# A change to a kernel

A Trainium2 kernel in raw Bass. Each change is traced through the code before it is run; then its result is given, and at the end why.

## The kernel

This version passes the check below. Parts that the changes do not touch are left out, as marked.

~~~python
from contextlib import ExitStack
import concourse.bass as bass
from concourse import mybir
F32 = mybir.dt.float32
F32R = mybir.dt.float32r
U32 = mybir.dt.uint32
ALU = mybir.AluOpType
ACT = mybir.ActivationFunctionType
AX = mybir.AxisListType
P = 128
HEAD = 4
EPS = 1e-5
GROUPS, PER_GROUP = 4, 4
TOP_GROUPS, TOP_K = 2, 4
ROUTED_SCALE = 2.5
SHARED = 2
BLOCK = 512
TILES = BLOCK // P
NEAR_ZERO = 2.0 ** -24
def macaron_kernel(nc, x, Wqkv_w, Wqkv_b, gn_w, gn_b, out_w, out_b, router_w, bias,
                   gate_w, up_w, down_w, sh_gate_w, sh_up_w, sh_down_w, out):
    BATCH, SEQ, D = x.shape
    E = router_w.shape[0]
    UNITS = SHARED + E
    PAIR = 2 * UNITS
    BT = SEQ // P
    NBLK = BATCH * SEQ // BLOCK
# ... lines 28 to 39 stand in the diff
    ATT_OPS = 20
    assert D == P and BT * P == SEQ and NBLK == 2 * BATCH and E == GROUPS * PER_GROUP
    x_v = x.rearrange("b (p j) d -> b p j d", j=BT)
    out_v = out.rearrange("b (p h j) d -> b h p j d", h=2, j=TILES)
    ctx = ExitStack()
    with ctx:
        def sb(name, shape, dt=F32):
            return ctx.enter_context(nc.sbuf_tensor(name, shape, dt))
        def pb(name):
            return ctx.enter_context(nc.psum_tensor(name, [P, 512], F32))
        def sem(name):
            return ctx.enter_context(nc.semaphore(name))
        X = sb("X", [P, BATCH * BT, P])
# ... lines 53 to 58 stand in the diff
        SU = sb("SU", [P, SUS, BLOCK])
        A = sb("A", [P, SLOTS, BLOCK])
        A_hi = sb("A_hi", [P, SLOTS, BLOCK], F32R)
        A_lo = sb("A_lo", [P, SLOTS, BLOCK], F32R)
        CB = sb("CB", [P, E, BLOCK])
# ... lines 64 to 88 left out
        masked = sb("masked", [P, TILES, E])
        top8 = sb("top8", [P, TILES, 8])
        idx8 = sb("idx8", [P, TILES, 8], U32)
        hot = sb("hot", [P, TILES, E, TOP_K])
        emask = sb("emask", [P, TILES, E])
# ... lines 94 to 111 stand in the diff
        Wv_in = sb("Wv_in", [P, P])
        Wo_in = sb("Wo_in", [P, P])
        WkT = sb("WkT", [P, P])
        WvT = sb("WvT", [P, P])
        WoT = sb("WoT", [P, P])
        bk = sb("bk", [P, 1])
        bvb = sb("bvb", [P, P])
        bob = sb("bob", [P, P])
        gw = sb("gw", [P, 1])
        gb = sb("gb", [P, 1])
# ... lines 122 to 127 left out
        XA = sb("XA", [P, BT, P + 1])
        XAT = sb("XAT", [P, BT, P])
# ... lines 130 to 132 left out
        P1 = sb("P1", [P, P])
# ... lines 134 to 136 left out
        Mf = sb("Mf", [P, P])
# ... lines 138 to 148 left out
        gsc1 = sb("gsc1", [P, 1])
        gms = sb("gms", [P, 1])
        gsh = sb("gsh", [P, 1])
        z1 = sb("z1", [P, 1])
# ... lines 153 to 159 stand in the diff
        prepP = pb("prepP")
        backP = pb("backP")
        attP = pb("attP")
        combT = nc.dram_tensor("combT", [STEPS, E, BLOCK], F32, kind="Internal").ap()
        x_first, x_rest = sem("x_first"), sem("x_rest")
        w_in = [sem(f"w_in{i}") for i in range(1 + E // ESEM)]
        router_in, small_in = sem("router_in"), sem("small_in")
        const_seq = sem("const_seq")
        w_hi_done, w_lo_done = sem("w_hi_done"), sem("w_lo_done")
        setup_psum, setup_sb = sem("setup_psum"), sem("setup_sb")
        gate_done, up_done, down_done = sem("gate_done"), sem("up_done"), sem("down_done")
        silu_done, mul_done = sem("silu_done"), sem("mul_done")
        weighted, pool_weighted = sem("weighted"), sem("pool_weighted")
        high_done, low_done = sem("high_done"), sem("low_done")
# ... lines 174 to 184 stand in the diff
        att_pe = sem("att_pe")
        att_act = sem("att_act")
        xa_ready = sem("xa_ready")
        attended = sem("attended")
# ... lines 189 to 196 left out
        def _(sp):
# ... lines 198 to 206 left out
            for g in range(E // ESEM):
                for i, w in enumerate((gate_w, up_w, down_w)):
                    sp.dma_start(W_in[:, SHARED + g * ESEM:SHARED + (g + 1) * ESEM, i, :],
                                 w[g * ESEM:(g + 1) * ESEM].rearrange("e k m -> k e m")
                                 ).then_inc(w_in[1 + g], 16)
                if g == 0:
# ... lines 213 to 229 stand in the diff
                dst = out_v[bass.ds(blk // 2, 1), bass.ds(blk % 2, 1)]
                sp.dma_start(dst.rearrange("b h p j d -> (b h p) j d"),
                             X[:, bass.ds(blk * TILES, TILES), :]).then_inc(stored, 16)
            spread_weights(0, True)
            with sp.Fori(1, NBLK + 1) as t:
# ... lines 235 to 241 left out
        def _(pool):
            def split_low(unit):
                pool.wait_ge(w_hi_done, unit + 1)
                pool.tensor_tensor(W_lo[:, unit, :, :], W_in[:, unit, :, :],
                                   W_hi[:, unit, :, :].bitcast(F32),
                                   ALU.subtract).then_inc(w_lo_done, 1)
            def split_activations(n, slot):
                pool.wait_ge(high_done, n + 1)
                pool.tensor_tensor(A_lo[:, slot, :], A[:, slot, :], A_hi[:, slot, :].bitcast(F32),
                                   ALU.subtract).then_inc(low_done, 1)
            def step_rstd(t):
                pool.wait_ge(stats_seq, 4 * (t + 1))
                pool.tensor_tensor(rstd[:, :], vareps[:, :], half[:, 0:TILES],
# ... lines 255 to 260 stand in the diff
            pool.wait_ge(const_seq, 3)
            pool.affine_select(out=ident[:, :], in_=ident[:, :], compare_op=ALU.not_equal, fill=1.0,
                               base=0, pattern=[[-1, P]], channel_multiplier=1).then_inc(const_seq, 1)
            step_rstd(0)
            pool.memset(before[:, :, :, :], 1.0).then_inc(const_seq, 1)
            pool.memset(XA[:, :, :], 1.0).then_inc(const_seq, 1)
# ... lines 267 to 275 left out
            pool.affine_select(out=heads, in_=heads, compare_op=ALU.is_ge, fill=0.0, base=0,
                               pattern=[[-HEAD, P // HEAD], [0, HEAD]],
                               channel_multiplier=1).then_inc(const_seq, 1)
            pool.wait_ge(const_seq, 11)
            pool.affine_select(out=heads, in_=heads, compare_op=ALU.is_ge, fill=0.0, base=HEAD - 1,
                               pattern=[[HEAD, P // HEAD], [0, HEAD]],
                               channel_multiplier=-1).then_inc(const_seq, 1)
            def pair(p, first, attention, last):
# ... lines 284 to 318 stand in the diff
        @block.tensor
        def _(pe):
            def product(dst, hi_w, lo_w, hi_x, lo_x, start, stop):
                pe.matmul(dst, hi_w, hi_x, start=start, stop=False)
                pe.matmul(dst, lo_w, hi_x, start=False, stop=False)
                return pe.matmul(dst, hi_w, lo_x, start=False, stop=stop)
            def down(n, u, t):
# ... lines 326 to 329 left out
                product(yP[:, :], W_hi[:, w, 2, :], W_lo[:, w, 2, :], A_hi[:, u % SLOTS, :],
                        A_lo[:, u % SLOTS, :], w == 0, w == UNITS - 1).then_inc(down_done, 1)
            def transpose_back(t):
                pe.wait_ge(y_copied, t + 1)
                for j in range(TILES):
# ... lines 335 to 414 stand in the diff
                    if u < PAIR:
                        if first and u < UNITS:
                            pe.wait_ge(w_lo_done, u + 1)
                        if w == 0:
                            pe.wait_ge(xt_lo_ready, t0 + s + 1)
                        for i, (dst, done, left) in enumerate(((gateP[u % 2], gate_done, silu_done),
                                                               (upP[u % 2], up_done, mul_done))):
                            if not (first and u < 2):
                                pe.wait_ge(left, n + u - 1)
                            product(dst[:, :], W_hi[:, w, i, :], W_lo[:, w, i, :], XT_hi[:, s, :],
# ... lines 425 to 439 stand in the diff
                        attention_stage(u, p - ATT0)
            pe.wait_ge(const_seq, IDENT_AT)
# ... lines 442 to 458 stand in the diff
        def _(act):
            def split_high(unit):
                if unit == 0:
                    act.wait_ge(w_in[0], 48)
                if unit >= SHARED and (unit - SHARED) % ESEM == 0:
                    act.wait_ge(w_in[1 + (unit - SHARED) // ESEM], 48)
                act.copy(W_hi[:, unit, :, :], W_in[:, unit, :, :]).then_inc(w_hi_done, 1)
# ... lines 466 to 474 stand in the diff
                ins.then_inc(xn_ready, 1)
            def next_high(t, q):
                act.wait_ge(xt_done, t + 1)
                act.copy(XT_hi[:, q, :], prepP[:, :]).then_inc(xt_hi_ready, 1)
            def route_silu(t):
                act.wait_ge(route_seq, ROUTE_OPS * t + 3)
                act.activation(sil[:, :, :], lg[:, :, :], ACT.Silu).then_inc(silu_route, 1)
            def copy_weights(t):
# ... lines 483 to 511 stand in the diff
                n, t0 = PAIR * p, 2 * p
                for u in range(PAIR + (LAG + 1 if last else 0)):
                    w, s = u % UNITS, u // UNITS
                    if w == LAG and not (first and s == 0):
                        copy_y(t0 + s - 1)
                    if u < PAIR:
                        act.wait_ge(gate_done, n + u + 1)
# ... lines 519 to 526 stand in the diff
                            act.wait_ge(mul_done, n + v + 1)
                        else:
                            act.wait_ge(*weighted_by(t0 + v // UNITS, v % UNITS))
# ... lines 530 to 541 stand in the diff
                        if w == 17:
# ... lines 543 to 576 stand in the diff
        def _(dve):
            def merge_stats(seq, base, halves, nmean_out, var_out, tmp):
                dve.wait_ge(seq, base + 1)
                dve.tensor_tensor(tmp[:, 0, :], halves[:, :, 1], halves[:, :, 4], ALU.add)
# ... lines 581 to 588 left out
                dve.tensor_tensor(var_out, tmp[:, 3, :], tmp[:, 4, :], ALU.add).then_inc(seq, 1)
            def stats(t, blk):
                for j in range(TILES):
                    ins = dve.bn_stats(bst[:, j, :], X[:, bass.ds(blk * TILES + j, 1), :]
# ... lines 593 to 602 stand in the diff
                sel4 = sel[:, :, :].rearrange("p t (g i) -> p (t g) i", i=PER_GROUP)
                if part == 0:
                    dve.wait_ge(logits_done, t + 1)
                    flat = prepP[:, 0:TILES * E]
# ... lines 607 to 677 left out
                if part == 7:
# ... lines 679 to 684 left out
                    dve.tensor_reduce(wsum[:, :], wsel[:, :, :], AX.X, ALU.add).then_inc(norm_seq, 1)
                    dve.wait_ge(norm_seq, 3 * t + 1)
                    dve.tensor_scalar(wsum[:, :], wsum[:, :], 1e-20, None, ALU.add).then_inc(norm_seq, 1)
                    dve.wait_ge(norm_seq, 3 * t + 2)
# ... lines 689 to 695 stand in the diff
                xb = X[:, bass.ds(blk * TILES, TILES), :].rearrange("p j d -> p (j d)")
                dve.scalar_tensor_tensor(xb, backP[:, :], 0.5, xb, ALU.mult,
# ... lines 698 to 721 stand in the diff
                                             ALU.mult, ALU.add)
                    dve.scalar_tensor_tensor(rv[:, :], bvb[:, :], float(SEQ), attP[:, P:2 * P],
# ... lines 724 to 730 stand in the diff
                    dve.wait_ge(att_seq, v + 9)
                    dve.tensor_tensor(Mm[:, :], Mf[:, :], blk1[:, :], ALU.mult).then_inc(att_seq, 1)
                if u == 25:
                    dve.wait_ge(att_pe, 12 * b + 7)
                    dve.wait_ge(att_act, 6 * b + 5)
# ... lines 736 to 742 stand in the diff
                    dve.tensor_copy(gmean[:, :], attP[:, 2 * P:2 * P + 1])
                    dve.tensor_tensor(dev[:, :], chmean[:, :], attP[:, 2 * P:2 * P + 1],
                                      ALU.subtract).then_inc(att_seq, 1)
# ... lines 746 to 756 stand in the diff
                    dve.tensor_tensor(gms[:, :], gmean[:, :], gsc1[:, :], ALU.mult)
                    dve.tensor_scalar(ATs[:, :], AT[:, 0:P], gsc1[:, :], None, ALU.mult).then_inc(att_seq, 1)
                    dve.wait_ge(att_seq, v + 17)
                    dve.tensor_tensor(gsh[:, :], gb[:, :], gms[:, :], ALU.subtract).then_inc(att_seq, 1)
                    dve.wait_ge(att_seq, v + 18)
                    dve.scalar_tensor_tensor(z1[:, :], AT[:, P:P + 1], gsc1[:, :], gsh[:, :],
# ... lines 763 to 792 stand in the diff
                                  ALU.mult).then_inc(weighted, 1)
            def pair(p, first, attention, last):
                n, t0 = PAIR * p, 2 * p
                for u in range(PAIR):
                    w, s = u % UNITS, u // UNITS
                    if w in (13, 14) and not (last and s == 1):
                        dve.wait_ge(route_seq, ROUTE_OPS * (t0 + s + 1) + (21 if w == 13 else 22))
                    if not (first and u == 0):
                        weight(p, u - 1, first)
                    dve.wait_ge(silu_done, n + u + 1)
                    dve.wait_ge(up_done, n + u + 1)
                    if w < SHARED:
                        if not (first and u < SLOTS):
                            dve.wait_ge(low_done, n + u + 1 - SLOTS)
                        dst = A[:, u % SLOTS, :]
                    else:
                        if (w - SUS) in POOL_WEIGHTED:
# ... lines 810 to 816 stand in the diff
                        if w == 0:
                            if first and s == 0:
                                dve.wait_ge(x_rest, 16 * BATCH)
# ... lines 820 to 848 stand in the diff
            residual(STEPS - 1, NBLK - 1)
_INS = ["L0_attn_x", "L0_attn_Wqkv_w", "L0_attn_Wqkv_b", "L0_attn_gn_w", "L0_attn_gn_b",
        "L0_attn_out_w", "L0_attn_out_b", "L0_ffn_router_w", "L0_ffn_bias", "L0_ffn_gate_w",
# ... lines 852 to 871 left out
~~~

## The check

Each version is built for the chip and then run in the instruction-level simulator with its race detector on. The run must end, and the outputs must be finite and agree with the reference within bounds. A version can fail by a data race, a semaphore race, a deadlock, NaN or inf, wrong values, a read of memory that it has not written, or a refusal by the build. The simulator fills memory that was never written with NaN and refuses most reads of bytes that still belong to an earlier tile.

## Change 1, to the kernel above

~~~diff
--- before.py
+++ after.py
@@ -28,12 +28,14 @@
     STEPS = 2 * NBLK
     PAIRS = STEPS // 2
     LAST = PAIRS - 1
-    ATT0, ATT1 = 1, BATCH + 1
+    ATT0, ATT1 = 2, BATCH + 2
     LAG = 4
     SUS = 3
     SLOTS = 4
     POOL_WEIGHTED = (9, 11, 13, 15)
     ESEM = 4
+    CSEM = 2
+    AHEAD = 8
     ROUTE_OPS = 27
     IDENT_AT = 4
     CONSTS = 12
@@ -53,6 +55,7 @@
         W_in = sb("W_in", [P, UNITS, 3, P])
         W_hi = sb("W_hi", [P, UNITS, 3, P], F32R)
         W_lo = sb("W_lo", [P, UNITS, 3, P], F32R)
+        XT = sb("XT", [P, BLOCK])
         XT_hi = sb("XT_hi", [P, 2, BLOCK], F32R)
         XT_lo = sb("XT_lo", [P, 2, BLOCK], F32R)
         S = sb("S", [P, 2, BLOCK])
@@ -94,18 +97,18 @@
         wsel = sb("wsel", [P, TILES, E])
         wsum = sb("wsum", [P, TILES])
         wrec = sb("wrec", [P, TILES])
-        comb = sb("comb", [P, TILES, E])
-        CT = sb("CT", [E, BLOCK])
+        comb = sb("comb", [P, E, TILES])
+        CT = sb("CT", [E * TILES, P])
         ones = sb("ones", [P, P])
         ident = sb("ident", [P, P])
+        warm = sb("warm", [P, 1])
         half = sb("half", [P, BT])
         before = sb("before", [P, TILES, GROUPS, GROUPS])
         enum = sb("enum", [P, TILES, E, TOP_K])
         blk1 = sb("blk1", [P, P])
         blkm = sb("blkm", [P, P])
         R_in = sb("R_in", [E, P])
-        RT_hi = sb("RT_hi", [P, E], F32R)
-        RT_lo = sb("RT_lo", [P, E], F32R)
+        RT = sb("RT", [P, E])
         ebias = sb("ebias", [P, TILES, E])
         Wq = sb("Wq", [P, P + 1])
         Wk_in = sb("Wk_in", [P, P])
@@ -153,7 +156,7 @@
         zb = sb("zb", [P, P])
         ATs = sb("ATs", [P, P])
         Bm = sb("Bm", [P, P])
-        brow = sb("brow", [P, P])
+        brow = Mf
         gateP = [pb("gateP0"), pb("gateP1")]
         upP = [pb("upP0"), pb("upP1")]
         yP = pb("yP")
@@ -174,11 +177,12 @@
         y_copied, y_back, x_updated = sem("y_copied"), sem("y_back"), sem("x_updated")
         stats_seq, rstd_ready, xn_ready = sem("stats_seq"), sem("rstd_ready"), sem("xn_ready")
         xt_done, xt_hi_ready, xt_lo_ready = sem("xt_done"), sem("xt_hi_ready"), sem("xt_lo_ready")
+        xt_ready = sem("xt_ready")
         logits_done, silu_route, route_seq = sem("logits_done"), sem("silu_route"), sem("route_seq")
         norm_seq = sem("norm_seq")
         z_ready, row_added = sem("z_ready"), sem("row_added")
         ct_done, ct_ready, ct_stored = sem("ct_done"), sem("ct_ready"), sem("ct_stored")
-        cb_in = [sem(f"cb_in{i}") for i in range(E // ESEM)]
+        cb_in = [sem(f"cb_in{i}") for i in range(E // CSEM)]
         stored = sem("stored")
         att_seq = sem("att_seq")
         att_pow = sem("att_pow")
@@ -213,17 +217,28 @@
                     sp.dma_start(X[:, TILES:BT, :], x_v[0][:, TILES:BT, :]).then_inc(x_rest, 16)
             for b in range(1, BATCH):
                 sp.dma_start(X[:, b * BT:(b + 1) * BT, :], x_v[b]).then_inc(x_rest, 16)
+            for dst, src in ((Wq[:, 0:P], Wqkv_w[0:P]),
+                             (Wq[:, P:P + 1], Wqkv_b[0:P].unsqueeze(1)),
+                             (Wk_in[:, :], Wqkv_w[P:2 * P]),
+                             (Wv_in[:, :], Wqkv_w[2 * P:3 * P]),
+                             (Wo_in[:, :], out_w),
+                             (bk[:, :], Wqkv_b[P:2 * P].unsqueeze(1)),
+                             (gw[:, :], gn_w.unsqueeze(1)),
+                             (gb[:, :], gn_b.unsqueeze(1)),
+                             (bvb[:, :], Wqkv_b[2 * P:3 * P].unsqueeze(0).broadcast_to([P, P])),
+                             (bob[:, :], out_b.unsqueeze(0).broadcast_to([P, P]))):
+                sp.dma_start(dst, src).then_inc(small_in, 16)
             def spread_weights(t, first):
                 sp.wait_ge(ct_ready, t + 1)
-                sp.dma_start(combT[bass.ds(t, 1)].rearrange("o e n -> (o e) n"),
+                sp.dma_start(combT[bass.ds(t, 1)].rearrange("o e (j p) -> (o e j) p", p=P),
                              CT[:, :]).then_inc(ct_stored, 16)
                 sp.wait_ge(ct_stored, 16 * (t + 1))
-                for g in range(E // ESEM):
+                for g in range(E // CSEM):
                     if not first:
-                        sp.wait_ge(high_done, UNITS * (t - 1) + SHARED + (g + 1) * ESEM)
-                    src = combT[bass.ds(t, 1), g * ESEM:(g + 1) * ESEM, :]
-                    sp.dma_start(CB[:, g * ESEM:(g + 1) * ESEM, :],
-                                 src.broadcast_to([P, ESEM, BLOCK])).then_inc(cb_in[g], 16)
+                        sp.wait_ge(high_done, UNITS * (t - 1) + SHARED + (g + 1) * CSEM)
+                    src = combT[bass.ds(t, 1), g * CSEM:(g + 1) * CSEM, :]
+                    sp.dma_start(CB[:, g * CSEM:(g + 1) * CSEM, :],
+                                 src.broadcast_to([P, CSEM, BLOCK])).then_inc(cb_in[g], 16)
             def store(t):
                 sp.wait_ge(x_updated, t + 1)
                 blk = t - NBLK
@@ -255,6 +270,11 @@
                                    ALU.pow).then_inc(rstd_ready, 1)
                 pool.wait_ge(rstd_ready, 2 * t + 1)
                 pool.tensor_tensor(shift[:, :], nmean[:, :], rstd[:, :], ALU.mult).then_inc(rstd_ready, 1)
+            def next_low(t, q):
+                pool.wait_ge(xt_ready, t + 1)
+                pool.wait_ge(xt_hi_ready, t + 1)
+                pool.tensor_tensor(XT_lo[:, q, :], XT[:, :], XT_hi[:, q, :].bitcast(F32),
+                                   ALU.subtract).then_inc(xt_lo_ready, 1)
             pool.memset(ident[:, :], 0.0).then_inc(const_seq, 1)
             pool.memset(half[:, :], -0.5).then_inc(const_seq, 1)
             pool.memset(ones[:, :], 1.0).then_inc(const_seq, 1)
@@ -284,35 +304,40 @@
                 n = PAIR * p
                 for u in range(PAIR):
                     w, s = u % UNITS, u // UNITS
-                    if first and u + LAG < UNITS:
-                        split_low(u + LAG)
+                    if first and u + AHEAD < UNITS:
+                        split_low(u + AHEAD)
                     if w in POOL_WEIGHTED:
                         pool.wait_ge(mul_done, n + u + 1)
                         pool.wait_ge(low_done, n + u + 1 - SLOTS)
-                        pool.wait_ge(cb_in[(w - SHARED) // ESEM], 16 * (2 * p + s + 1))
+                        pool.wait_ge(cb_in[(w - SHARED) // CSEM], 16 * (2 * p + s + 1))
                         pool.tensor_tensor(A[:, u % SLOTS, :], SU[:, u % SUS, :], CB[:, w - SHARED, :],
                                            ALU.mult).then_inc(pool_weighted, 1)
                     if w == 1 and not (last and s == 1):
                         step_rstd(2 * p + s + 1)
-                    if attention and u == 10:
+                    if w == 7 and not (last and s == 1):
+                        next_low(2 * p + s + 1, (s + 1) % 2)
+                    if attention and u == 5:
                         pool.wait_ge(att_seq, ATT_OPS * (p - ATT0) + 4)
                         pool.tensor_tensor(arstd[:, :], avar[:, :], half[:, :],
                                            ALU.pow).then_inc(att_pow, 1)
                         pool.wait_ge(att_pow, 3 * (p - ATT0) + 1)
                         pool.tensor_tensor(ashift[:, :], anmean[:, :], arstd[:, :],
                                            ALU.mult).then_inc(att_pow, 1)
-                    if attention and u == 28:
+                    if attention and u == 30:
                         pool.wait_ge(att_seq, ATT_OPS * (p - ATT0) + 15)
                         pool.tensor_tensor(grstd[:, :], gvar[:, :], half[:, 0:1],
                                            ALU.pow).then_inc(att_pow, 1)
                     if not (first and u == 0):
                         split_activations(n + u - 1, (u - 1) % SLOTS)
-            for unit in range(LAG):
+            next_low(0, 0)
+            for unit in range(AHEAD):
                 split_low(unit)
             pair(0, True, False, False)
+            for p in range(1, ATT0):
+                pair(p, False, False, False)
             with pool.Fori(ATT0, ATT1) as p:
                 pair(p, False, True, False)
-            with pool.Fori(ATT1, LAST) as p:
+            for p in range(ATT1, LAST):
                 pair(p, False, False, False)
             pair(LAST, False, False, True)
             split_activations(PAIR * PAIRS - 1, (PAIR - 1) % SLOTS)
@@ -335,80 +360,78 @@
                     mm = pe.transpose(backP[:, j * P:(j + 1) * P], YT[:, j * P:(j + 1) * P], ident[:, :])
                 mm.then_inc(y_back, 1)
             def transpose_next(t):
-                pe.wait_ge(xn_ready, t + 1)
+                pe.wait_ge(xn_ready, 2 * (t + 1))
                 for j in range(TILES):
                     mm = pe.transpose(prepP[:, j * P:(j + 1) * P], XN[:, j, :], ident[:, :])
                 mm.then_inc(xt_done, 1)
-            def logits(t, q):
-                pe.wait_ge(xt_lo_ready, t + 1)
+            def logits(t):
+                pe.wait_ge(xt_hi_ready, t + 1)
+                pe.wait_ge(xt_ready, t + 1)
                 for j in range(TILES):
-                    hi, lo = XT_hi[:, q, j * P:(j + 1) * P], XT_lo[:, q, j * P:(j + 1) * P]
-                    mm = product(prepP[:, j * E:(j + 1) * E], hi, lo, RT_hi[:, :], RT_lo[:, :], True, True)
+                    mm = pe.matmul(prepP[:, j * E:(j + 1) * E], XT[:, j * P:(j + 1) * P], RT[:, :],
+                                   start=True, stop=True)
                 mm.then_inc(logits_done, 1)
             def transpose_weights(t):
                 pe.wait_ge(route_seq, ROUTE_OPS * (t + 1))
-                for j in range(TILES):
-                    mm = pe.transpose(prepP[0:E, j * P:(j + 1) * P], comb[:, j, :], ident[:, :])
-                mm.then_inc(ct_done, 1)
+                pe.transpose(prepP[0:E * TILES, 0:P], comb[:, :, :].rearrange("p e j -> p (e j)"),
+                             ident[:, :]).then_inc(ct_done, 1)
             def attention_stage(u, b):
                 v = ATT_OPS * b
-                if u in (12, 14):
-                    g = (u - 12) // 2
-                    if g == 0:
-                        pe.wait_ge(xa_ready, b + 1)
-                    else:
-                        pe.wait_ge(att_act, 6 * b + 1)
-                    for j in range(TILES):
-                        mm = pe.transpose(attP[:, j * P:(j + 1) * P], XA[:, g * TILES + j, 0:P], ident[:, :])
-                    mm.then_inc(att_pe, 1)
-                if u == 16:
-                    pe.wait_ge(att_act, 6 * b + 2)
+                if u == 12:
+                    pe.wait_ge(xa_ready, b + 1)
                     for j in range(BT):
                         mm = pe.matmul(attP[:, 0:P + 1], XA[:, j, 0:P], XA[:, j, :],
                                        start=(j == 0), stop=(j == BT - 1))
                     mm.then_inc(att_pe, 1)
-                if u == 18:
-                    pe.wait_ge(att_act, 6 * b + 3)
+                if u in (12, 15):
+                    g = (u - 12) // 3
+                    if g == 0:
+                        pe.wait_ge(x_updated, 2 * (b + ATT0))
+                    else:
+                        pe.wait_ge(att_act, 6 * b + 2)
+                    for j in range(TILES):
+                        mm = pe.transpose(backP[:, j * P:(j + 1) * P], XA[:, g * TILES + j, 0:P], ident[:, :])
+                    mm.then_inc(att_pe, 1)
+                if u == 17:
+                    pe.wait_ge(att_act, 6 * b + 1)
                     pe.wait_ge(att_seq, v + 5)
                     pe.matmul(attP[:, 0:P], GS[:, 0:P], WvT[:, :], start=True, stop=True)
                     pe.matmul(attP[:, P:2 * P], s_row[:, :], WvT[:, :], start=True, stop=True)
                     pe.matmul(attP[:, 2 * P:3 * P], s_row[:, :], ident[:, :],
                               start=True, stop=True).then_inc(att_pe, 1)
-                if u == 20:
+                if u == 19:
                     pe.wait_ge(att_seq, v + 8)
                     pe.matmul(attP[:, 0:P], WkT[:, :], P1[:, :], start=True, stop=True).then_inc(att_pe, 1)
-                if u == 22:
+                if u == 21:
                     pe.wait_ge(att_seq, v + 10)
                     pe.matmul(attP[:, 0:P + 1], Mm[:, :], Wq[:, :], start=True, stop=True)
                     pe.matmul(attP[:, 2 * P:3 * P], Wq[:, 0:P], Mm[:, :],
                               start=True, stop=True).then_inc(att_pe, 1)
-                if u == 24:
+                if u == 23:
                     pe.wait_ge(att_act, 6 * b + 5)
                     pe.matmul(attP[:, 0:P + 1], Am[:, :], Gc[:, :], start=True, stop=True).then_inc(att_pe, 1)
                 if u == 26:
                     pe.wait_ge(att_seq, v + 12)
                     pe.matmul(attP[:, 2 * P:2 * P + 1], blkm[:, :], chmean[:, :],
                               start=True, stop=True).then_inc(att_pe, 1)
-                if u == 27:
+                if u == 28:
                     pe.wait_ge(att_seq, v + 14)
                     pe.matmul(attP[:, 3 * P:3 * P + 1], blkm[:, :], dev2[:, :],
                               start=True, stop=True).then_inc(att_pe, 1)
-                if u == 29:
+                if u == 32:
                     pe.wait_ge(att_seq, v + 19)
                     pe.matmul(attP[:, 0:P], ATs[:, :], WoT[:, :], start=True, stop=True)
                     pe.matmul(attP[:, P:2 * P], zb[:, :], WoT[:, :], start=True, stop=True).then_inc(att_pe, 1)
-                if u in (31, 33):
-                    g = (u - 31) // 2
-                    if g == 0:
-                        pe.wait_ge(att_act, 6 * b + 6)
-                        pe.wait_ge(att_seq, v + 20)
-                    else:
-                        pe.wait_ge(attended, 2 * b + 1)
-                    for j in range(TILES):
-                        mm = pe.matmul(attP[:, j * P:(j + 1) * P], XAT[:, g * TILES + j, :], Bm[:, :],
-                                       start=True, stop=True)
-                    mm.then_inc(att_pe, 1)
-            def pair(p, first, attention, last):
+                if u == 34:
+                    pe.wait_ge(att_act, 6 * b + 6)
+                    pe.wait_ge(att_seq, v + 20)
+                    pe.wait_ge(x_updated, 2 * (b + ATT0) + 1)
+                    for g, bank in enumerate((attP, backP)):
+                        for j in range(TILES):
+                            mm = pe.matmul(bank[:, j * P:(j + 1) * P], XAT[:, g * TILES + j, :], Bm[:, :],
+                                           start=True, stop=True)
+                        mm.then_inc(att_pe, 1)
+            def pair(p, first, attention, last, after=False):
                 n, t0 = PAIR * p, 2 * p
                 for u in range(PAIR + (LAG if last else 0)):
                     w, s = u % UNITS, u // UNITS
@@ -425,15 +448,19 @@
                                     XT_lo[:, s, :], True, True).then_inc(done, 1)
                     if not (first and u < LAG):
                         down(n, u - LAG, t0 + (u - LAG) // UNITS)
-                    if w == 5 and not (first and s == 0):
+                    if w == 6 and not (first and s == 0):
+                        if attention and s == 1:
+                            pe.wait_ge(att_act, 6 * (p - ATT0) + 3)
+                        if s == 0 and after:
+                            pe.wait_ge(attended, 2 * (p - ATT0 + 1))
                         transpose_back(t0 + s - 1)
-                    if first and u == 2:
+                    if first and u == 1:
                         transpose_weights(0)
                     if not (last and s >= 1):
-                        if w == 4:
+                        if w == 5:
                             transpose_next(t0 + s + 1)
                         if w == 7:
-                            logits(t0 + s + 1, (s + 1) % 2)
+                            logits(t0 + s + 1)
                         if w == 16:
                             transpose_weights(t0 + s + 1)
                     if attention:
@@ -442,17 +469,19 @@
             pe.wait_ge(router_in, 32)
             pe.transpose(attP[:, 3 * P:3 * P + E], R_in[:, :], ident[0:E, 0:E]).then_inc(setup_psum, 1)
             transpose_next(0)
-            pe.wait_ge(setup_sb, 2)
-            logits(0, 0)
+            pe.wait_ge(setup_sb, 1)
+            logits(0)
             pe.wait_ge(small_in, 16 * 10)
             for i, w in enumerate((Wk_in, Wv_in, Wo_in)):
                 mm = pe.transpose(attP[:, i * P:(i + 1) * P], w[:, :], ident[:, :])
             mm.then_inc(setup_psum, 1)
             pair(0, True, False, False)
+            for p in range(1, ATT0):
+                pair(p, False, False, False)
             with pe.Fori(ATT0, ATT1) as p:
-                pair(p, False, True, False)
-            with pe.Fori(ATT1, LAST) as p:
-                pair(p, False, False, False)
+                pair(p, False, True, False, True)
+            for p in range(ATT1, LAST):
+                pair(p, False, False, False, p == ATT1)
             pair(LAST, False, False, True)
             transpose_back(STEPS - 1)
         @block.scalar
@@ -466,9 +495,9 @@
             def copy_y(t):
                 act.wait_ge(down_done, UNITS * (t + 1))
                 act.copy(YT[:, :], yP[:, :]).then_inc(y_copied, 1)
-            def normalise(t, blk):
+            def normalise(t, blk, half_of):
                 act.wait_ge(rstd_ready, 2 * (t + 1))
-                for j in range(TILES):
+                for j in range(2 * half_of, 2 * half_of + 2):
                     ins = act.activation(XN[:, j, :], X[:, bass.ds(blk * TILES + j, 1), :]
                                          .rearrange("p o d -> p (o d)"), ACT.Identity,
                                          scale=rstd[:, j:j + 1], bias=shift[:, j:j + 1])
@@ -483,29 +512,29 @@
                 act.wait_ge(ct_done, t + 1)
                 if not (isinstance(t, int) and t == 0):
                     act.wait_ge(ct_stored, 16 * t)
-                act.copy(CT[:, :], prepP[0:E, :]).then_inc(ct_ready, 1)
+                act.copy(CT[:, :], prepP[0:E * TILES, 0:P]).then_inc(ct_ready, 1)
             def attention_stage(u, b):
-                if u in (11, 12):
-                    if u == 11:
+                if 7 <= u < 11:
+                    if u == 7:
                         act.wait_ge(att_pow, 3 * b + 2)
-                    for j in range(TILES * (u - 11), TILES * (u - 10)):
+                    for j in range(2 * (u - 7), 2 * (u - 6)):
                         ins = act.activation(XA[:, j, 0:P], X[:, bass.ds(b * BT + j, 1), :]
                                              .rearrange("p o d -> p (o d)"), ACT.Identity,
                                              scale=arstd[:, j:j + 1], bias=ashift[:, j:j + 1])
-                    if u == 12:
+                    if u == 10:
                         ins.then_inc(xa_ready, 1)
-                if u in (13, 15):
-                    g = (u - 13) // 2
-                    act.wait_ge(att_pe, 12 * b + 1 + g)
-                    act.copy(XAT[:, g * TILES:(g + 1) * TILES, :], attP[:, :]).then_inc(att_act, 1)
-                if u == 17:
-                    act.wait_ge(att_pe, 12 * b + 3)
+                if u == 13:
+                    act.wait_ge(att_pe, 12 * b + 1)
                     act.copy(GS[:, :], attP[:, 0:P + 1]).then_inc(att_act, 1)
-                if u == 23:
+                if u in (13, 16):
+                    g = (u - 13) // 3
+                    act.wait_ge(att_pe, 12 * b + 2 + g)
+                    act.copy(XAT[:, g * TILES:(g + 1) * TILES, :], backP[:, :]).then_inc(att_act, 1)
+                if u == 22:
                     act.wait_ge(att_pe, 12 * b + 6)
                     act.copy(AT[:, :], attP[:, 0:P + 1]).then_inc(att_act, 1)
                     act.copy(Am[:, :], attP[:, 2 * P:3 * P]).then_inc(att_act, 1)
-                if u == 30:
+                if u == 33:
                     act.wait_ge(att_pe, 12 * b + 10)
                     act.copy(Bm[:, :], attP[:, 0:P]).then_inc(att_act, 1)
             def pair(p, first, attention, last):
@@ -519,8 +548,10 @@
                         if not (first and u < 2):
                             act.wait_ge(mul_done, n + u - 1)
                         act.activation(S[:, u % 2, :], gateP[u % 2][:, :], ACT.Silu).then_inc(silu_done, 1)
-                    if first and u + LAG < UNITS:
-                        split_high(u + LAG)
+                    if first and u == 1:
+                        copy_weights(0)
+                    if first and u + AHEAD < UNITS:
+                        split_high(u + AHEAD)
                     if u <= PAIR and not (first and u == 0):
                         v = u - 1
                         if v % UNITS < SHARED:
@@ -530,12 +561,10 @@
                         if not (first and v < SLOTS):
                             act.wait_ge(down_done, n + v + 1 - SLOTS)
                         act.copy(A_hi[:, v % SLOTS, :], A[:, v % SLOTS, :]).then_inc(high_done, 1)
-                    if first and u == 2:
-                        copy_weights(0)
                     if not (last and s >= 1):
-                        if w == 2:
-                            normalise(t0 + s + 1, 2 * ((p + s) % BATCH) + (1 - s))
-                        if w == 5:
+                        if w in (2, 3):
+                            normalise(t0 + s + 1, 2 * ((p + s) % BATCH) + (1 - s), w - 2)
+                        if w == 6:
                             next_high(t0 + s + 1, (s + 1) % 2)
                         if w == 9:
                             route_silu(t0 + s + 1)
@@ -543,34 +572,28 @@
                             copy_weights(t0 + s + 1)
                     if attention:
                         attention_stage(u, p - ATT0)
-            for dst, src in ((Wq[:, 0:P], Wqkv_w[0:P]),
-                             (Wq[:, P:P + 1], Wqkv_b[0:P].unsqueeze(1)),
-                             (Wk_in[:, :], Wqkv_w[P:2 * P]),
-                             (Wv_in[:, :], Wqkv_w[2 * P:3 * P]),
-                             (Wo_in[:, :], out_w),
-                             (bk[:, :], Wqkv_b[P:2 * P].unsqueeze(1)),
-                             (gw[:, :], gn_w.unsqueeze(1)),
-                             (gb[:, :], gn_b.unsqueeze(1)),
-                             (bvb[:, :], Wqkv_b[2 * P:3 * P].unsqueeze(0).broadcast_to([P, P])),
-                             (bob[:, :], out_b.unsqueeze(0).broadcast_to([P, P]))):
-                act.dma_start(dst, src).then_inc(small_in, 16)
-            normalise(0, 0)
+            act.wait_ge(const_seq, 2)
+            act.activation(warm[:, :], half[:, 0:1], ACT.Silu)
+            normalise(0, 0, 0)
+            normalise(0, 0, 1)
             next_high(0, 0)
             act.wait_ge(setup_psum, 1)
-            act.copy(RT_hi[:, :], attP[:, 3 * P:3 * P + E]).then_inc(setup_sb, 1)
+            act.copy(RT[:, :], attP[:, 3 * P:3 * P + E]).then_inc(setup_sb, 1)
             for unit in range(SHARED):
+                split_high(unit)
+            route_silu(0)
+            for unit in range(SHARED, AHEAD):
                 split_high(unit)
             act.wait_ge(setup_psum, 2)
             act.copy(WkT[:, :], attP[:, 0:P]).then_inc(setup_sb, 1)
             act.copy(WvT[:, :], attP[:, P:2 * P]).then_inc(setup_sb, 1)
             act.copy(WoT[:, :], attP[:, 2 * P:3 * P]).then_inc(setup_sb, 1)
-            route_silu(0)
-            for unit in range(SHARED, LAG):
-                split_high(unit)
             pair(0, True, False, False)
+            for p in range(1, ATT0):
+                pair(p, False, False, False)
             with act.Fori(ATT0, ATT1) as p:
                 pair(p, False, True, False)
-            with act.Fori(ATT1, LAST) as p:
+            for p in range(ATT1, LAST):
                 pair(p, False, False, False)
             pair(LAST, False, False, True)
         @block.vector
@@ -593,10 +616,11 @@
                                        .rearrange("p o d -> p (o d)"))
                 ins.then_inc(stats_seq, 1)
                 merge_stats(stats_seq, 4 * t, bst, nmean[:, :], vareps[:, :], parts)
-            def next_low(t, q):
-                dve.wait_ge(xt_hi_ready, t + 1)
-                dve.tensor_tensor(XT_lo[:, q, :], prepP[:, :], XT_hi[:, q, :].bitcast(F32),
-                                  ALU.subtract).then_inc(xt_lo_ready, 1)
+            def next_full(t):
+                dve.wait_ge(xt_done, t + 1)
+                if not (isinstance(t, int) and t == 0):
+                    dve.wait_ge(xt_lo_ready, t)
+                dve.tensor_copy(XT[:, :], prepP[:, :]).then_inc(xt_ready, 1)
             G16 = TILES * GROUPS
             def route(t, part):
                 base = ROUTE_OPS * t
@@ -689,7 +713,7 @@
                     dve.reciprocal(wrec[:, :], wsum[:, :]).then_inc(norm_seq, 1)
                     dve.wait_ge(norm_seq, 3 * t + 3)
                     rec = wrec[:, :].unsqueeze(2).broadcast_to([P, TILES, E])
-                    dve.scalar_tensor_tensor(comb[:, :, :], wsel[:, :, :], ROUTED_SCALE, rec,
+                    dve.scalar_tensor_tensor(comb[:, :, :].rearrange("p e j -> p j e"), wsel[:, :, :], ROUTED_SCALE, rec,
                                              ALU.mult, ALU.mult).then_inc(route_seq, 1)
             def residual(t, blk):
                 dve.wait_ge(y_back, t + 1)
@@ -698,24 +722,24 @@
                                          ALU.add).then_inc(x_updated, 1)
             def attention_stage(u, b):
                 v = ATT_OPS * b
-                if 6 < u <= 9 or u == 10:
-                    j0 = 2 * (u - 7)
-                    if u == 7:
+                if 1 <= u <= 4:
+                    j0 = 2 * (u - 1)
+                    if u == 1:
                         dve.wait_ge(x_updated, 2 * b + 2)
                     for j in (j0, j0 + 1):
                         ins = dve.bn_stats(ast[:, j, :], X[:, bass.ds(b * BT + j, 1), :]
                                            .rearrange("p o d -> p (o d)"))
-                    if u == 10:
+                    if u == 4:
                         ins.then_inc(att_seq, 1)
                         merge_stats(att_seq, v, ast, anmean[:, :], avar[:, :], aparts)
-                if u == 17:
-                    dve.wait_ge(att_act, 6 * b + 3)
+                if u == 16:
+                    dve.wait_ge(att_act, 6 * b + 1)
                     dve.tensor_scalar(s_row[:, :], ones[:, :], GS[:, P:P + 1], None,
                                       ALU.mult).then_inc(att_seq, 1)
                     dve.tensor_scalar(Gc[:, P:P + 1], GS[:, P:P + 1], 1.0 / SEQ, None, ALU.mult)
                     dve.tensor_scalar(nmu[:, :], GS[:, P:P + 1], -1.0 / SEQ / SEQ, None, ALU.mult)
                     dve.tensor_scalar(Gn[:, :], GS[:, 0:P], 1.0 / SEQ, None, ALU.mult).then_inc(att_seq, 1)
-                if u == 19:
+                if u == 18:
                     dve.wait_ge(att_pe, 12 * b + 4)
                     dve.wait_ge(att_seq, v + 6)
                     dve.scalar_tensor_tensor(P1[:, :], bvb[:, :], GS[:, P:P + 1], attP[:, 0:P],
@@ -724,7 +748,7 @@
                                              ALU.mult, ALU.add).then_inc(att_seq, 1)
                     dve.scalar_tensor_tensor(Gc[:, 0:P], attP[:, 2 * P:3 * P], nmu[:, :], Gn[:, :],
                                              ALU.mult, ALU.add).then_inc(att_seq, 1)
-                if u == 21:
+                if u == 20:
                     dve.wait_ge(att_pe, 12 * b + 5)
                     dve.scalar_tensor_tensor(Mf[:, :], rv[:, :], bk[:, :], attP[:, 0:P],
                                              ALU.mult, ALU.add).then_inc(att_seq, 1)
@@ -736,7 +760,7 @@
                     dve.tensor_tensor(quad[:, :], attP[:, 0:P], AT[:, 0:P], ALU.mult).then_inc(att_seq, 1)
                     dve.tensor_tensor(chmean[:, :], attP[:, P:P + 1], AT[:, P:P + 1],
                                       ALU.add).then_inc(att_seq, 1)
-                if u == 26:
+                if u == 27:
                     dve.wait_ge(att_seq, v + 12)
                     dve.tensor_reduce(chvar[:, :], quad[:, :], AX.X, ALU.add)
                     dve.wait_ge(att_pe, 12 * b + 8)
@@ -746,11 +770,11 @@
                     dve.wait_ge(att_seq, v + 13)
                     dve.scalar_tensor_tensor(dev2[:, :], dev[:, :], dev[:, :], chvar[:, :],
                                              ALU.mult, ALU.add).then_inc(att_seq, 1)
-                if u == 27:
+                if u == 29:
                     dve.wait_ge(att_pe, 12 * b + 9)
                     dve.tensor_scalar(gvar[:, :], attP[:, 3 * P:3 * P + 1], EPS, None,
                                       ALU.add).then_inc(att_seq, 1)
-                if u == 28:
+                if u == 31:
                     dve.wait_ge(att_pow, 3 * b + 3)
                     dve.tensor_tensor(gsc1[:, :], grstd[:, :], gw[:, :], ALU.mult).then_inc(att_seq, 1)
                     dve.wait_ge(att_seq, v + 16)
@@ -763,30 +787,30 @@
                                              ALU.mult, ALU.add).then_inc(z_ready, 1)
                     dve.wait_ge(z_ready, b + 1)
                     dve.tensor_scalar(zb[:, :], ones[:, :], z1[:, :], None, ALU.mult).then_inc(att_seq, 1)
-                if u == 30:
+                if u == 33:
                     dve.wait_ge(att_pe, 12 * b + 10)
                     dve.wait_ge(att_act, 6 * b + 6)
                     dve.tensor_tensor(brow[:, :], attP[:, P:2 * P], bob[:, :], ALU.add).then_inc(att_seq, 1)
-                if u in (31, 33):
-                    g = (u - 31) // 2
-                    xb = X[:, bass.ds(b * BT + g * TILES, TILES), :]
+                if u == 34:
                     dve.wait_ge(att_seq, v + 20)
-                    dve.tensor_tensor(xb, xb, brow[:, :].unsqueeze(1).broadcast_to([P, TILES, P]),
-                                      ALU.add).then_inc(row_added, 1)
-                if u in (32, 34):
-                    g = (u - 32) // 2
-                    xb = X[:, bass.ds(b * BT + g * TILES, TILES), :].rearrange("p j d -> p (j d)")
-                    dve.wait_ge(att_pe, 12 * b + 11 + g)
-                    dve.wait_ge(row_added, 2 * b + 1 + g)
-                    dve.tensor_tensor(xb, attP[:, :], xb, ALU.add).then_inc(attended, 1)
+                    for g in range(BT // TILES):
+                        xb = X[:, bass.ds(b * BT + g * TILES, TILES), :]
+                        dve.tensor_tensor(xb, xb, brow[:, :].unsqueeze(1).broadcast_to([P, TILES, P]),
+                                          ALU.add).then_inc(row_added, 1)
+                if u == 35:
+                    for g, bank in enumerate((attP, backP)):
+                        xb = X[:, bass.ds(b * BT + g * TILES, TILES), :].rearrange("p j d -> p (j d)")
+                        dve.wait_ge(att_pe, 12 * b + 11 + g)
+                        dve.wait_ge(row_added, 2 * b + 1 + g)
+                        dve.tensor_tensor(xb, bank[:, :], xb, ALU.add).then_inc(attended, 1)
             def weight(p, u, first):
                 n, w, s = PAIR * p, u % UNITS, u // UNITS
                 if w < SHARED or w in POOL_WEIGHTED:
                     return
                 e = w - SHARED
                 dve.wait_ge(mul_done, n + u + 1)
-                if e % ESEM == 0 or w - 1 in POOL_WEIGHTED:
-                    dve.wait_ge(cb_in[e // ESEM], 16 * (2 * p + s + 1))
+                if e % CSEM == 0 or w - 1 in POOL_WEIGHTED:
+                    dve.wait_ge(cb_in[e // CSEM], 16 * (2 * p + s + 1))
                 if not (first and u < SLOTS):
                     dve.wait_ge(low_done, n + u + 1 - SLOTS)
                 dve.tensor_tensor(A[:, u % SLOTS, :], SU[:, u % SUS, :], CB[:, e, :],
@@ -810,7 +834,7 @@
                             dve.wait_ge(*weighted_by(t0 + s, w - SUS))
                         dst = SU[:, u % SUS, :]
                     dve.tensor_tensor(dst, upP[u % 2][:, :], S[:, u % 2, :], ALU.mult).then_inc(mul_done, 1)
-                    if w == 6 and not (first and s == 0):
+                    if w == 7 and not (first and s == 0):
                         residual(t0 + s - 1, 2 * ((p - 1 + s) % BATCH) + (1 - s))
                     if not (last and s == 1):
                         t, blk = t0 + s + 1, 2 * ((p + s) % BATCH) + (1 - s)
@@ -820,29 +844,28 @@
                             if not first:
                                 dve.wait_ge(mul_done, n)
                             stats(t, blk)
-                        if w == 5:
-                            next_low(t, (s + 1) % 2)
+                        if w == 6:
+                            next_full(t)
                         if 8 <= w < 16:
                             route(t, w - 8)
                     if attention:
                         attention_stage(u, p - ATT0)
             dve.wait_ge(x_first, 16)
             stats(0, 0)
-            dve.wait_ge(setup_sb, 1)
-            dve.tensor_tensor(RT_lo[:, :], attP[:, 3 * P:3 * P + E], RT_hi[:, :].bitcast(F32),
-                              ALU.subtract).then_inc(setup_sb, 1)
-            next_low(0, 0)
+            next_full(0)
             dve.wait_ge(router_in, 32)
             dve.wait_ge(const_seq, CONSTS)
-            dve.tensor_scalar(blkm[:, :], blk1[:, :], 1.0 / HEAD, None, ALU.mult)
+            dve.tensor_scalar(blkm[:, :], blk1[:, :], 1.0 / HEAD, None, ALU.mult).then_inc(attended, 2)
             for part in range(8):
                 if part in (5, 6):
                     dve.wait_ge(route_seq, 21 if part == 5 else 22)
                 route(0, part)
             pair(0, True, False, False)
+            for p in range(1, ATT0):
+                pair(p, False, False, False)
             with dve.Fori(ATT0, ATT1) as p:
                 pair(p, False, True, False)
-            with dve.Fori(ATT1, LAST) as p:
+            for p in range(ATT1, LAST):
                 pair(p, False, False, False)
             pair(LAST, False, False, True)
             weight(LAST, PAIR - 1, False)
~~~

### Trace

1. Hunks, in order.
   - Constants: ATT0/ATT1 move one pair later; CSEM=2, AHEAD=8.
   - Buffers: XT [P,512] is new. comb becomes [P,E,TILES], CT becomes [64,128], RT replaces RT_hi/RT_lo, warm is new, and `brow = Mf`.
   - Semaphores: `xt_ready` is new; `cb_in` becomes 8 semaphores.
   - SP: the small loads move here; the combT store view and the CB loads change.
   - Pool: `next_low` arrives, split lookahead is 8, attention slots move.
   - PE: fp32 logits from XT, one weight transpose, and attention uses attP and backP.
   - ACT: normalise in halves, a warm Silu, setup reordered.
   - DVE: `next_full` replaces `next_low`; attention slots move; `attended` is pre-incremented by 2.
   - All engines: the last loop is unrolled.

2. Attention counts, with UNITS=18 and PAIR=36. att_pe: u=12 gives 1 and 2, u=15 gives 3, then 17→4, 19→5, 21→6, 23→7, 26→8, 28→9, 32→10, 34→11 and 12. The waits 12b+1 through 12b+11+g match. att_act: u=13 gives GS 1 and XAT 2, u=16→3, u=22→4 and 5, u=33→6; these match. att_seq: u=4→4, u=16→5 and 6, u=18→7 and 8, u=20→9 and 10, u=25→11 and 12, u=27→13 and 14, u=29→15, u=31→16 to 19, u=33→20. All match.

3. Could the shifted stages deadlock? PE u=28 needs DVE u=27, which needs PE u=26. Pool u=30 needs att_seq 15 from DVE u=29. DVE u=31 needs pool u=30 and, through `weight(30)`, low_done n+27, which pool issued at u=27. PE u=32 needs DVE u=31. ACT u=33 needs PE u=32, DVE u=33 needs ACT u=33, PE u=34 needs both, and DVE u=35 needs PE u=34. Every edge points to an equal or earlier slot already issued, so there is no cycle.

4. Is backP free for each new use? At u=6 `transpose_back(2p-1)` fills it; the residual at u=7 raises x_updated to 2p. PE u=12 waits `2 * (b + ATT0)` = 2p. At u=24 PE waits att_act 6b+3, the second XAT copy. The residual at u=25 raises x_updated to 2p+1, which u=34 awaits. The following u=6 waits `attended` 2*(p-ATT0+1): for p=ATT0 that is 2, supplied by the setup increment; for the next pair 4, supplied by two adds. The bank is ordered. The Trainium skill's overview says compute semaphores increment by 1, while the setup instruction gives 2; whether the builder objects is not printed, so this remains a small risk.

5. Is X of batch b complete and unread while attention updates it? Step 2b+1 is added at pair b+1, u=7; stats at pair b+2, u=1 await x_updated 2b+2. The update ends at pair b+2, u=35. The second half's first statistics for that batch come in pair BATCH+b-1, s=1. This needs BATCH of at least 4; BATCH is not printed, but the schedule is consistent for 4 or more.

6. Does `brow = Mf` clobber a live value? Mf is written and consumed at u=20 (v+9, v+10). brow is written at u=33 after waits through v+18, and read at u=34 after v+20. The next Mf write is in the next pair's u=20, after the row_added waits at u=35. Lifetimes are disjoint.

7. Weight layout: transposing comb viewed `p (e j)` gives row e*4+j, 64 rows of 128 tokens. The store view `(o e j) p` puts row e*4+j at combT[t,e,j*128+p]. That agrees with XT's token columns. CB group g holds experts 2g and 2g+1; reloading it waits high_done through the last expert of the group. DVE waits at every even e; pool waits for its own odd e = 7, 9, 11, 13. This holds.

8. Start-up. ACT runs route_silu(0) before waiting setup_psum 2. PE issues logits(0) after setup_sb 1, xt_hi_ready 1 and xt_ready 1, before the small_in wait, so DVE can route. Pool finishes its constants before `next_low(0, 0)`, so CONSTS is reachable. The warm activation reads half after const_seq 2, which the second memset raises. The ACT copy of CT at u=1 waits ct_done 1, issued by PE at its own u=1. No cycle appears.

9. XT reuse: `next_full(t)` waits `xt_lo_ready, t`, so pool's read of step t-1 is done; DVE also passed logits_done t in route(t-1, 0), so PE's read is done. XT_lo slot reuse: pool waits xt_ready, which follows xt_done from a PE transpose issued after the products of step t-1. `xn_ready` gets 2 per step, matching 2*(t+1). fp32 operands are legal for `pe.matmul`. Space: +2048 for XT, -512 for brow, -1536 for CT, about -64 for the router; no growth.

10. prepP after transpose_next(t). ACT: `act.wait_ge(xt_done, t + 1)` then `act.copy(XT_hi[:, q, :], prepP[:, :])`. DVE: `dve.wait_ge(xt_done, t + 1)`, then `xt_lo_ready, t`, then `dve.tensor_copy(XT[:, :], prepP[:, :])`. Both read the whole 512-column bank on all partitions. Does anything order them? The removed DVE `next_low` waited xt_hi_ready, which put DVE after ACT. `next_full` has no such wait, and ACT waits nothing from DVE; xt_lo_ready t concerns the previous step. At t=0 both can start at xt_done 1: ACT has finished normalise, and DVE has finished stats(0), which normalise needed. Both engines are idle at that moment.

11. Is a read beside a read harmless? The Trainium skill's PSUM page says ScalarE and VectorE on one bank × quadrant at once raise PSUM_COLLISION, read with read included, and return wrong data. The kernel's own code agrees: DVE at u=33 waits `att_act, 6 * b + 6`, though brow consumes only attP columns that ACT does not produce; that wait only separates two reads of one bank. `logits` waiting both xt_hi_ready and xt_ready protects prepP from PE, not the two readers from each other.

12. Weighing. Counts, lifetimes and layout close. The unordered pair of prepP reads is met first, at step 0, and recurs every step. If the detector treats two readers of a PSUM bank as a conflict, the run stops there; the printed lines do not show how strict it is. The increment of 2 ranks below it. The forecast is a PSUM bank conflict between `next_high` and `next_full`, with a pass remaining possible if only accesses with a write are judged.

Verdict before the run: it fails with a data race (chance of passing: 42 in 100).

### Result

The version failed with a data race.

~~~text
PsumBankConflict: PSUM bank conflict (core 0): Activation READ(prepP) and the earlier DVE READ(prepP) both use PSUM bank 5, partitions 0-31, and nothing orders them: the earlier instruction is DVE instruction #12 and engine Activation is only synchronized with DVE instructions through #11.
Prior Instruction I-5265 : DVE TensorCopy wait:S[xt_done]>=1 out=[dt.float32@XT_set:[[512, 128], [1, 512]]] in=[dt.float32@prepP_set:[[512, 128], [1, 512]]]  update:S[xt_ready]++1
Current Instruction I-3631 : ACT TensorCopy wait:S[xt_done]>=1 out=[dt.float32r@XT_hi_set:[[1024, 128], [1, 512]]] in=[dt.float32@prepP_set:[[512, 128], [1, 512]]]  update:S[xt_hi_ready]++1
~~~

## Trying a fix

Step 10 found this fault. Activation READ(prepP), writing XT_hi, and DVE READ(prepP), writing XT, both wait only xt_done>=1 and share bank 5; Activation is synchronized with DVE through #11, not #12. The lost xt_hi_ready wait has to return in next_full, before its prepP read.

~~~diff
--- before.py
+++ after.py
@@ -618,5 +618,5 @@
                 merge_stats(stats_seq, 4 * t, bst, nmean[:, :], vareps[:, :], parts)
             def next_full(t):
-                dve.wait_ge(xt_done, t + 1)
+                dve.wait_ge(xt_hi_ready, t + 1)
                 if not (isinstance(t, int) and t == 0):
                     dve.wait_ge(xt_lo_ready, t)
~~~

ACT raises xt_hi_ready only after its read of prepP, and that read follows xt_done, so the DVE copy is ordered after both the transpose and the other reader. ACT's slot w == 6 needs only DVE work of earlier slots or work already issued before next_full, so no cycle arises. No count or space changes. A hidden second fault remains possible, chiefly in the moved attention stages or in X reuse if BATCH is below 4. Chance of passing: 83 in 100.

The patched version passed the check.

The run confirms the order of the two `prepP` reads and shows no second fault; the patched version was not run on a chip. The patch cures the fault: it supplies a real edge, and `xt_done` still holds through ACT. It gives up the overlap of the two copies and keeps the rest of the change. `next_high` could instead wait `xt_ready`.

## Why change 1 failed

The rule, from the message and the Trainium skill's PSUM page alike: two engines on one bank and quadrant need an order, reads included. The page measured ScalarE read with VectorE read raising `PSUM_COLLISION` and returning wrong data. Before the change, DVE `next_low` began with `dve.wait_ge(xt_hi_ready, t + 1)`; the subtraction moved to Pool and took that edge along. On a chip the two copies could therefore return wrong data where they overlap; no chip run of this kernel is shown.

The trace in hindsight. Step 10 decided it, and step 11 supplied the rule that reads beside reads collide.

Step 9 gives a wrong reason for the slot of `XT_lo`: that its transpose is "issued after the products of step t-1". `transpose_next(t0 + s + 1)` runs at `w == 5` of step t-1, with most of that step's products still to come. Slots alternate by `(s + 1) % 2`, so the earlier user is step t-2, whose products were all issued before; the conclusion holds. Step 1 says that the last loop is unrolled on all engines, but the diff does so on Pool, PE, ACT and DVE only and leaves SP's loops alone; nothing later rests on this.

Step 12 left open whether two readers count; the message says they do. The increment of 2 that steps 4 and 12 doubted was not refused: the failing version was built, and the patched version passed with it. Step 5's bound of BATCH at least 4 follows from the code; whether the shape meets it is not printed, though the pass fits it.

To carry over. When a consumer of a PSUM bank moves to another engine, list every read and write of that bank by the other engines and find an order, direct or through other instructions, between it and the moved access wherever the two share a 32-partition quadrant. The wait that ordered the old readers may have moved away with the removed instruction.
